# A change to a kernel

A Trainium2 kernel in Tile. Each change is traced through the code before it is run; then its result is given, and at the end why.

## The inputs

From the reference program:

~~~python
kernel_name = 'mk_perceiver_d2_seqx_r2_e4c3b0'
~~~

The reference program's inputs, by name, type and shape:

~~~text
x: float32 [1, 512, 512]
ctx_1024: float32 [1, 8192, 512]
mask_BxS2_bk0: bool [1, 8192]
mask_Bx1xSxS2_ik1: int32 [1, 1, 512, 8192]
L0_xattn_Wq: float32 [512, 512]
L0_xattn_bq: float32 [512]
L0_xattn_Wkv: float32 [1024, 512]
L0_xattn_bkv: float32 [1024]
L0_xattn_qn_w: float32 [32]
L0_xattn_qn_b: float32 [32]
L0_xattn_kn_w: float32 [32]
L0_xattn_kn_b: float32 [32]
L0_xattn_Wo: float32 [512, 512]
L0_xattn_bo: float32 [512]
L0_attn_w_qkv: float32 [512, 1536]
L0_attn_b_qkv: float32 [1536]
L0_attn_w_out: float32 [512, 512]
L0_attn_b_out: float32 [512]
L0_ffn_router: float32 [512, 8]
L0_ffn_W1: float32 [8, 512, 2048]
L0_ffn_W2: float32 [8, 2048, 512]
L1_xattn_Wq: float32 [512, 512]
L1_xattn_bq: float32 [512]
L1_xattn_Wk: float32 [512, 512]
L1_xattn_bk: float32 [512]
L1_xattn_Wv: float32 [512, 512]
L1_xattn_bv: float32 [512]
L1_xattn_Wo: float32 [512, 512]
L1_xattn_bo: float32 [512]
L1_attn_cantor_coords: float32 [1024]
L1_attn_Wq: float32 [512, 512]
L1_attn_Wk: float32 [512, 512]
L1_attn_Wv: float32 [512, 512]
L1_attn_Wo: float32 [512, 512]
L1_attn_bo: float32 [512]
L1_ffn_Wg: float32 [512, 8]
L1_ffn_W1: float32 [8, 512, 1024]
L1_ffn_W2: float32 [8, 1024, 512]
~~~

## The kernel

This version passes the check below. Parts that the changes do not touch are left out, as marked.

~~~python
import math
from contextlib import ExitStack
from types import SimpleNamespace
import concourse.bass as bass
import concourse.tile as tile
from concourse import mybir
from concourse._compat import with_exitstack
from concourse.masks import make_identity
F32 = mybir.dt.float32
BF16 = mybir.dt.bfloat16
F8 = mybir.dt.float8e4
I32 = mybir.dt.int32
# ... lines 13 to 16 left out
PSUM = bass.MemoryType.PSUM
P = 128
S = 512
D = 512
H = 16
HD = 32
# ... lines 23 to 25 left out
NG = 4
GH = 4
# ... lines 28 to 40 left out
SLOTS = 15
# ... lines 42 to 56 left out
):
# ... lines 58 to 87 left out
    with tile_pool(name="begins", bufs=1) as tmp, tile_pool(name="beginsps", bufs=1, space=PSUM) as tps:
# ... lines 89 to 113 left out
    earlier = const.tile([P, E, E], F32, name="earlier")
# ... lines 115 to 150 left out
    def load(pool, src, shape, tag, bufs=1):
# ... lines 152 to 154 left out
    def power(v):
        nc.scalar.activation(v, v, AF.Ln)
        nc.scalar.activation(v, v, AF.Exp, scale=-0.5)
        return v
    def inverse(to, src):
        nc.scalar.activation(to, src, AF.Ln)
        nc.scalar.activation(to, to, AF.Exp, scale=-1.0)
# ... lines 162 to 165 left out
    def layernorm_t(pool, psum, tag, xnT, off, order=range(NT), after=None):
        xn = pool.tile([P, NT, D], F32, name="xn", tag="xn", bufs=1)
        behind = None
        for i, t in enumerate(order):
            st = stats.pop(t, None)
# ... lines 171 to 188 left out
            if after is not None:
                if behind is not None:
                    after(behind, xn)
                behind = t
        if after is not None:
            after(behind, xn)
# ... lines 195 to 248 left out
    def q_transposed(pool, psum, qn, p):
# ... lines 250 to 256 left out
        qT = pool.tile([P, S], F32, name="qT", tag="qT", bufs=2)
        nc.scalar.copy(qT, tp)
        return qT
    def subtract_max(psum, m, qn, p):
        tp = psum.tile([P, 2, S], F32, name="mtp", tag="sc")
# ... lines 262 to 298 left out
    def attend_group(pool, psum, pacc, qn, kts, keys, values, mask, o_nat):
        def scores(qT, p, kt, w):
            ps = psum.tile([P, 2, S], F32, name="sc", tag="sc")
            m = mask(kt)
            for j in range(2):
                k = keys(kt, p, j)
                r = HR * j
                nc.tensor.matmul(
                    ps[:, j, 0:w], lhsT=k, rhs=qT[r : r + k.shape[0], 0:w],
# ... lines 308 to 313 left out
        def maxima(p, hooks):
            qT = q_transposed(pool, psum, qn, p)
            m = pool.tile([P, 2, S], F32, name="mx", tag="mx", bufs=2)
            for i, (kt, w) in enumerate(kts):
                ps = scores(qT, p, kt, w)
# ... lines 319 to 325 left out
        def weighted(qT, p, hooks):
            acc = pacc.tile([P, S], F32, name="acc", tag="acc")
            def values_of(i, pT):
                kt, w = kts[i]
                for j in range(2):
                    nc.tensor.matmul(
                        acc[HR * j : HR * j + HD + 1, 0:w], lhsT=values(kt, 2 * p + j),
                        rhs=pT[:, j, 0:w], start=(i == 0), stop=(i == len(kts) - 1),
                    )
            last = None
            for i, (kt, w) in enumerate(kts):
                ps = scores(qT, p, kt, w)
                pT = pool.tile([P, 2, S], F32, name="pT", tag="pT", bufs=2)
                nc.scalar.activation(pT[:, :, 0:w], ps[:, :, 0:w], AF.Exp)
                if last is not None:
                    values_of(i - 1, last)
                last = pT
# ... lines 343 to 350 left out
        at = min(4, len(kts) - 1)
        m0 = maxima(0, {})
        m1 = maxima(1, {at: lambda: shifted(m0, 0)})
        weighted(qT2[0], 0, {at: lambda: shifted(m1, 1)})
        weighted(qT2[1], 1, {})
    def key_projection(psum, tag, wk, src, off, n, bias, dst):
        ps = psum.tile([P, 2, n], F32, name="kps", tag=tag)
# ... lines 358 to 366 left out
        ps = psum.tile([P, n, P], F32, name="vps", tag=tag)
# ... lines 368 to 384 left out
    def cross_attention0():
        with ExitStack() as st:
# ... lines 387 to 389 left out
            pacc = st.enter_context(tile_pool(name="c0acc", bufs=1, space=PSUM))
# ... lines 391 to 414 left out
            for g in range(NG):
# ... lines 416 to 420 left out
                for i in range(NCHUNK // 2):
                    ps = psum.tile([P, n, 2 * P], F32, name="kvps", tag="sc")
# ... lines 423 to 470 left out
    def cross_attention1():
        with ExitStack() as st:
# ... lines 473 to 475 left out
            pacc = st.enter_context(tile_pool(name="c1acc", bufs=1, space=PSUM))
# ... lines 477 to 488 left out
            mp = st.enter_context(tile_pool(name="c1m", bufs=2))
            masked = mp.tile([P, NKT, S], F8, name="masked", tag="masked", bufs=1)
            for g in range(NG):
# ... lines 492 to 495 left out
                for i in range(NCHUNK):
                    if g == 0:
                        for k in range(i * TPC, (i + 1) * TPC):
                            mi = mp.tile([P, S], I32, name="mi", tag="mi")
                            nc.gpsimd.dma_start(out=mi, in_=a["mask"][:, k])
                            nc.vector.tensor_scalar(
                                masked[:, k, :], mi, 1.0, None, ALU.is_equal, saturate=False
# ... lines 503 to 516 left out
                attend_group(
# ... lines 518 to 520 left out
                    lambda k: (slice(0, S), masked[:, k, :]), o_nat,
                )
                finish_group(pool, psum, o_nat, wo)
    def tile_list(tmp, psum, counts, bad, tag, out):
# ... lines 525 to 533 left out
        ps = psum.tile([n, 1], F32, name="plc", tag=tag)
        nc.tensor.matmul(ps, lhsT=tri, rhs=some, start=True, stop=True)
# ... lines 536 to 538 left out
        taken = tmp.tile([n, SLOTS], F32, name="taken", tag="taken")
        nc.vector.tensor_scalar(taken, steps[0:n, 0:SLOTS], place, some, ALU.is_equal, ALU.mult)
        yield
        ps = psum.tile([1, SLOTS + 1], F32, name="row", tag=tag)
        nc.tensor.matmul(ps[:, 0:SLOTS], lhsT=begins, rhs=taken, start=True, stop=True)
        nc.tensor.matmul(ps[:, SLOTS : SLOTS + 1], lhsT=ones[0:n, 0:1], rhs=some, start=True, stop=True)
        across = psum.tile([SLOTS, P], F32, name="krp", tag=tag)
        nc.tensor.matmul(across, lhsT=taken, rhs=rows, start=True, stop=True)
# ... lines 547 to 550 left out
        row = tmp.tile([1, SLOTS + 1], F32, name="row", tag="row")
        nc.vector.tensor_copy(row, ps)
        engine = nc.vector if bad is None else nc.gpsimd
# ... lines 554 to 562 left out
    class Banks:
        def __init__(self, st, name):
            self.st, self.name, self.held = st, name, None
            self.again()
        def again(self, bufs=4):
            if self.held is not None:
                self.held.close()
            self.held = self.st.enter_context(ExitStack())
            self.pool = self.held.enter_context(tile_pool(name=self.name, bufs=bufs, space=PSUM))
            return self.pool
    def key_mask(pool, krow):
        t = pool.tile([P, SLOTS * P], BF16, name="kmask", tag="kmask", bufs=1)
# ... lines 575 to 582 left out
    def ctx_slots(pool, irow, bufs=4):
        slots = []
        step = CH // P
        _, index = nc.values_load_multi_w_load_instructions(
# ... lines 587 to 598 left out
    def in_quads(pool, psum, pacc, qT, wo, bv, late, splits=None):
        splits = splits or nc.vector
        count = [0]
        k = SimpleNamespace(ones32=ones[:, 0:HD], most={}, shifts={}, sums={}, o={}, d={}, bufs={"s": 3, "m": 3}, pairs=0, rowwise=False, negs={})
        k.pool, k.tags = psum, "sm"
        def tile_s(shape=(P, S), name="sc", dtype=F32):
            count[0] += 1
            tag = k.tags[count[0] % len(k.tags)]
            return k.pool.tile(list(shape), dtype, name=name, tag=tag, bufs=k.bufs[tag])
        def tile_pair(name):
            if not k.pairs:
                both = [tile_s(name=name) for _ in range(2)]
                return both, None
            t = k.pool.tile([P, 2, S], F32, name=name, tag="w", bufs=k.pairs)
            return [t[:, i, :] for i in range(2)], t
        def subtract(g, h, ps, w=S, start=False, stop=True):
            r = slice(HD * h, HD * h + 3)
            nc.tensor.matmul(ps, lhsT=ones16[r, :], rhs=k.shifts[g][r, 0:w], start=start, stop=stop)
        def shift_of(g):
            neg = k.negs.pop(g, None) or pool.tile([P, GH, NT], F32, name="neg", tag="neg")
# ... lines 619 to 621 left out
            def part(i):
                for h in (2 * i, 2 * i + 1):
                    tp = tile_s(name="mtp")
# ... lines 625 to 634 left out
                    to = mparts[g % 2][:, :, :, i].rearrange("p t h -> p h t")
                    splits.tensor_copy(to, rest)
                    if i < 2:
                        left = pool.tile([P, GH, NT], F32, name=f"left{i}", tag=f"left{i}")
                        splits.tensor_tensor(left, rest, to, ALU.subtract)
                        rest = left
            def rows():
                tb = tile_s((P, S), "stp", BF16)
                for t in range(NT):
                    nc.tensor.transpose(
                        tb[:, t * P : (t + 1) * P], mparts[g % 2][:, t].rearrange("p h r -> p (h r)"), ident16
                    )
                k.shifts[g] = pool.tile([P, S], BF16, name="shift", tag="shift", bufs=NG)
                nc.vector.tensor_copy(k.shifts[g], tb)
            if k.rowwise:
                return [split if k.rowwise == "whole" else top, rows]
            return [lambda: part(0), lambda: (part(1), split()), rows]
        def begin(g):
            k.sums[g] = [pacc.tile([P, S], F32, name=name, tag=name) for name in ("acc", "den")]
        def divided(g, r, d, acc, den):
            inverse(d[:, r], den)
            nc.vector.tensor_tensor(k.o[g][:, r], acc, d[:, r], ALU.mult)
            if bv is not None:
                nc.scalar.activation(k.o[g][:, r], k.o[g][:, r], AF.Identity, bias=bv[:, g : g + 1])
        def finish_part(g, r, acc, den):
            if g not in k.o:
                k.o[g] = late().tile([P, S], F32, name="o", tag="o", bufs=2)
            divided(g, r, late().tile([P, S], F32, name="d", tag="d", bufs=1), acc, den)
        def finish(g, pieces=1):
            if pieces > 1:
                for i in range(pieces):
                    r = slice(i * S // pieces, (i + 1) * S // pieces)
                    finish_part(g, r, k.sums[g][0][:, r], k.sums[g][1][:, r])
                return
            k.o[g] = late().tile([P, S], F32, name="o", tag="o", bufs=2)
            nc.scalar.copy(k.o[g], k.sums[g][0])
            k.d[g] = late().tile([P, S], F32, name="d", tag="d", bufs=1)
            nc.scalar.activation(k.d[g], k.sums[g][1], AF.Ln)
        def quotient(g):
            nc.scalar.activation(k.d[g], k.d[g], AF.Exp, scale=-1.0)
            nc.gpsimd.tensor_tensor(k.o[g], k.o[g], k.d[g], ALU.mult)
            if bv is not None:
                nc.scalar.activation(k.o[g], k.o[g], AF.Identity, bias=bv[:, g : g + 1])
        def outputs(g, tiles):
            both = [(t, ps) for i in range(0, len(tiles), 2) for t, ps in zip(tiles[i : i + 2], tile_pair("ops")[0])]
            if g == NG - 1:
                for t, ps in both:
                    nc.tensor.matmul(ps, lhsT=ident, rhs=x[:, t, :], start=True, stop=False)
            for t, ps in both:
                nc.tensor.matmul(
                    ps, lhsT=k.o[g][:, t * P : (t + 1) * P], rhs=wo()[:, g, :], start=(g < NG - 1), stop=True
                )
                if g == NG - 1:
                    x_from(t, ps)
                else:
                    nc.vector.tensor_tensor(x[:, t, :], x[:, t, :], ps, ALU.add)
        k.tile_s, k.tile_pair, k.subtract, k.shift_of = tile_s, tile_pair, subtract, shift_of
        k.begin, k.finish, k.finish_part, k.outputs, k.quotient = begin, finish, finish_part, outputs, quotient
        return k
    def in_order(order, steps, k):
        shifts = {}
        for step in order.split():
            name, *n = step[0], *[int(v) for v in step[1:].split(".") if v]
            if name == "S":
                g, i = n
                if i == 0:
                    shifts[g] = k.shift_of(g)
                shifts[g][i]()
            elif name == "D":
                k.quotient(*n)
            elif name == "O":
                k.outputs(n[0], range(2 * n[1], 2 * n[1] + 2))
            else:
                steps[name](*n)
    def attend_slots(pool, banks, pacc, kT, vN, qT, krow, wo, bv, late, keys, settle, values, unit, more, early, aside, beside, extra, plan, tail, phase=None):
        k = in_quads(pool, banks.pool, pacc, qT, wo, bv, late, nc.gpsimd)
        k.bufs["s"] = 4
        k.rowwise = True
        tops = k.tops = [pool.tile([P, GH, NT, 6], F32, name=f"tops{i}", tag=f"tops{i}", bufs=1) for i in range(2)]
        for t in tops:
# ... lines 715 to 724 stand in the diff
        part = S - rest
        units = [[(t, c * S, S, c)] for c in range(whole) for t in range(NT)]
        units += [
            [(t, whole * S, rest, whole), (NT - 1, whole * S + t * part, part, whole + t)] for t in range(NT - 1)
        ]
        assert len(units) == n and (NT - 1) * part == rest
        def compare(g, i, h, ps):
            at = 0
            for t, lo, w, _ in units[i]:
                nc.tensor.matmul(
                    ps[:, at : at + w], lhsT=qT[HD * h : HD * (h + 1), g, t * P : (t + 1) * P],
                    rhs=kT[HD * h : HD * (h + 1), g, lo : lo + w], start=True, stop=True,
                )
                at += w
        def take(g, i, h, ps):
            at = 0
            for t, lo, w, to in units[i]:
                masked = pool.tile([P, S], F32, name="masked", tag="masked", bufs=2)
                nc.vector.tensor_tensor_reduce(
                    masked[:, 0:w], ps[:, at : at + w], krow[:, lo : lo + w], 1.0, -BIG, ALU.add, ALU.max,
                    accum_out=tops[g % 2][:, h, t, to : to + 1],
                )
                at += w
        def maxima(g, i):
            tiles = [tile_s() for _ in range(GH)]
            for h in range(GH):
                compare(g, i, h, tiles[h])
            for h in range(GH):
                take(g, i, h, tiles[h])
        made = [min(2, max(0, early - 2 * c)) for c in range(PAIRS)]
        todo = list(range(early, n))
        def keep(make, s):
            make(s)
            made[s // 2] += 1
            if made[s // 2] == 4:
                more()
        coming = [iter(range(n)), iter(range(n))]
        def compares(which):
            for c in which:
                if c in "01":
                    maxima(int(c), next(coming[int(c)]))
        value = lambda: keep(values, todo.pop(0))
        if phase is not None:
            phase(lambda s: keep(keys, s), value, compares)
        for s, which in enumerate(plan.split() if phase is None else ()):
            keep(keys, s)
            compares(which)
            if s == 3:
                aside()
            beside()
        for step in tail.split():
            for c in step:
                if c in "01":
                    compares(c)
                elif c == "s":
                    settle(n - 1)
                elif c == "a":
                    steps = shift_of(0)
                    steps[0]()
                elif c == "b":
                    steps[1]()
                else:
                    value()
            beside()
# ... lines 789 to 823 stand in the diff
        def add_up(g, i, pT):
            engine = nc.gpsimd if g < NG - 1 else nc.vector
            if i % 4 == 0 or g == NG - 1 and i >= (n - 1) // 4 * 4:
                parts[g].append(pT)
                return
            to = parts[g][-1]
            if i % 4 == 1:
                to = late().tile([P, GH, S], F32, name="four", tag="four", bufs=5)
            engine.tensor_tensor(to, parts[g][-1], pT, ALU.add)
            parts[g][-1] = to
        def denominators(g, which, end):
            for j in which:
                if j == 0:
                    dens[g] = k.tile_s(name="den")
                for h in range(GH):
                    nc.tensor.matmul(
                        dens[g][HD * h : HD * (h + 1), :], lhsT=k.ones32, rhs=parts[g][j][:, h, :],
                        start=(j == 0), stop=(j == end - 1),
                    )
            if g < NG - 1:
                d = late().tile([P, S], F32, name="d", tag="d", bufs=1)
                nc.scalar.activation(d, dens[g], AF.Ln)
                dens[g] = d
        def divide(g):
# ... lines 848 to 882 stand in the diff
                    exp(pT, j, w[j][1])
                accumulate(2)
            add_up(g, i, pT)
            if i == n - 1 and g < NG - 1:
                fillers.extend((
                    (at + 3, lambda g=g: denominators(g, range(len(parts[g])), len(parts[g]))),
                    (at + 4, lambda g=g: divide(g)),
                    (at + (13 if g == NG - 2 else 10), lambda g=g: k.outputs(g, (0, 1))),
                    (at + (14 if g == NG - 2 else 11), lambda g=g: k.outputs(g, (2, 3))),
                ))
            behind.append((g, i, pT))
            fillers.sort(key=lambda f: f[0])
            if fillers and fillers[0][0] <= at:
                fillers.pop(0)[1]()
            if g == NG - 1 and i >= n - 2:
                lone = n - (n - 1) // 4 * 4
                whole = (n - 1) // 4
                end = whole + lone
                denominators(g, range(0, whole - 1) if i == n - 2 else range(whole - 1, end - 2), end)
        accumulate(1)
        denominators(NG - 1, range(end - 2, end), end)
        accumulate(1)
        for _, f in fillers:
            f()
        for i in range(2):
            r = slice(i * S // 2, (i + 1) * S // 2)
            k.finish_part(NG - 1, r, k.sums[NG - 1][:, r], dens[NG - 1][:, r])
        k.outputs(NG - 1, range(NT))
    def columns(pool, vector, tag):
        t = pool.tile([P, NG], F32, name=tag, tag=tag, bufs=1)
        nc.gpsimd.dma_start(out=t, in_=vector.rearrange("(g p) -> p g", p=P))
        return t
    biases = {}
    def columns_of(name):
        bq = columns(const, a[f"{name}_bq"], f"{name}_bq")
        nc.gpsimd.tensor_scalar(bq, bq, SCALE, None, ALU.mult)
        bk = padded_columns(const, a[f"{name}_bkT"], f"{name}_bk")
        biases[name] = bq, bk, columns(const, a[f"{name}_bv"], f"{name}_bv")
    def centre(pool, w):
        w = w.rearrange("p c (h d) -> p c h d", d=HD)
        shape = [P, w.shape[1], w.shape[2]]
        m = pool.tile(shape, F32, name="wm", tag=f"wm{shape[1]}_{shape[2]}")
        nc.vector.tensor_reduce(m, w, AX.X, ALU.add)
        nc.vector.tensor_scalar(m, m, 1.0 / HD, None, ALU.mult)
        nc.vector.tensor_tensor(w, w, m.unsqueeze(3).to_broadcast(shape + [HD]), ALU.subtract)
    def cross_slots0():
        with ExitStack() as st:
            pool = st.enter_context(tile_pool(name="f0", bufs=2))
            pacc = st.enter_context(tile_pool(name="f0acc", bufs=1, space=PSUM))
            banks = Banks(st, "f0ps")
            psum = banks.pool
            qT = pool.tile([P, NG, S], F32, name="qTf", tag="qTf", bufs=1)
            kT = pool.tile([P, NG, SLOTS * P], F32, name="kTf", tag="kTf", bufs=1)
            vN = pool.tile([P, SLOTS, D], F32, name="vNf", tag="vNf", bufs=1)
            kv = ExitStack()
            kvp = kv.enter_context(tile_pool(name="f0k", bufs=2))
            qp = kv.enter_context(tile_pool(name="f0q", bufs=2))
            wq = load(qp, a["L0_xattn_WqT"], [P, NC, D], "wq")
            wkv = kvp.tile([P, NG, NC, 2 * P], F32, name="wkvf", tag="wkvf", bufs=1)
            for g in range(NG):
                nc.scalar.dma_start(out=wkv[:, g], in_=a["L0_xattn_WkvT"][:, g])
            bq = bcast(qp, "L0_xattn_bq", D)
            bk = kvp.tile([P, D], F32, name="bkf", tag="bkf", bufs=1)
            nc.sync.dma_start(out=bk, in_=a["L0_xattn_bkv"][0:D].partition_broadcast(P))
            rows = qp.tile([4, GH, HD], F32, name="nrows", tag="nrows", bufs=1)
            for i, name in enumerate(("qn_w", "qn_b", "kn_w", "kn_b")):
                nc.gpsimd.dma_start(
                    out=rows[i : i + 1], in_=a[f"L0_xattn_{name}"].partition_broadcast(GH).unsqueeze(0)
                )
            bv = columns(pool, a["L0_xattn_bkv"][D : 2 * D], "bvC")
            bo = qp.tile([P, D], F32, name="boF", tag="boF", bufs=1)
            counts = qp.tile([P, NKT], F32, name="cnt0", tag="cnt", bufs=1)
            nc.vector.tensor_copy(counts, c8)
            found = []
            for _ in tile_list(qp, psum, counts, None, "s", found):
                pass
            irow, listed, krow_d = found
            slots, more = ctx_slots(kvp, irow, 5)
            for _ in range(4):
                more()
# ... lines 963 to 996 left out
            def turned(t):
# ... lines 998 to 1000 left out
                nc.scalar.activation(
                    qT[:, :, t * P : (t + 1) * P], tp, AF.Identity, scale=qs[:, 0:1], bias=qs[:, 1:2]
# ... lines 1003 to 1024 left out
            def settle(s):
# ... lines 1026 to 1028 left out
                nc.scalar.activation(
                    kT[:, :, s * P : (s + 1) * P], tp, AF.Identity, scale=nw[:, 2:3], bias=nw[:, 3:4]
# ... lines 1031 to 1039 left out
            def scanned():
                for _ in range(32 * (scan.at + 1) // SCANS - 32 * scan.at // SCANS):
                    scan.step(kvp)
                scan.at += 1
# ... lines 1044 to 1075 left out
            def listing():
                if not scan.steps:
                    scan.steps = scan.finish(late(), banks.pool, "m")
                next(scan.steps, None)
            def late():
                if not over:
                    kv.close()
                    over["pool"] = st.enter_context(tile_pool(name="f0w", bufs=2))
                    over["wo"] = load(over["pool"], a["L0_xattn_WoT"], [P, NG, D], "wof")
                return over["pool"]
            attend_slots(
                pool, banks, pacc, kT, vN, qT, krow, lambda: over["wo"], bv, late, keys, settle, values, unit,
# ... lines 1088 to 1097 left out
    def cross_slots1(irow, krow_d, vN):
        with ExitStack() as st:
            pool = st.enter_context(tile_pool(name="f1", bufs=2))
            pacc = st.enter_context(tile_pool(name="f1acc", bufs=1, space=PSUM))
            banks = Banks(st, "f1ps")
            psum = banks.pool
            qT = pool.tile([P, NG, S], F32, name="qTf", tag="qTf", bufs=1)
            kT = pool.tile([P, NG, SLOTS * P], F32, name="kTf", tag="kTf", bufs=1)
# ... lines 1106 to 1121 left out
            for g in range(NG):
# ... lines 1123 to 1128 left out
                nc.scalar.activation(qT[:, g, :], ps, AF.Identity, scale=SCALE, bias=bq[:, g : g + 1])
            def keys(s):
# ... lines 1131 to 1141 left out
                for j, g in enumerate(groups):
                    nc.scalar.activation(
                        kT[:, g, first : first + m * P], ps[:, j].rearrange("p m k -> p (m k)"), AF.Identity,
# ... lines 1145 to 1156 left out
            def late():
                if not over:
                    kv.close()
                    over["pool"] = st.enter_context(tile_pool(name="f1w", bufs=2))
                    over["wo"] = load(over["pool"], a["L1_xattn_WoT"], [P, NG, D], "wof")
                return over["pool"]
            attend_slots(
                pool, banks, pacc, kT, vN, qT, krow, lambda: over["wo"], bv, late, keys, lambda s: None, values, lambda s: None,
                more, AHEAD, lambda: add_bias(bo), lambda: None, [], PLAN1, LATE1,
            )
    class MaskScan:
        def __init__(self, pieces):
# ... lines 1169 to 1171 left out
            self.i = self.at = 0
            self.steps = None
        def step(self, pool):
# ... lines 1175 to 1177 left out
            mi = pool.tile([P, n, S], I32, name="mi8", tag="mi8", bufs=3)
            tc.keep_in_program_order(nc.sync.dma_start(out=mi, in_=a["mask"][:, i * n : (i + 1) * n]))
            to = slice(i * n, (i + 1) * n)
            tc.keep_in_program_order(nc.gpsimd.tensor_scalar(self.first[:, to], mi[:, :, 0], -1.0, None, ALU.mult))
            for j in range(n):
                c = slice(i * n + j, i * n + j + 1)
                square = pool.tile([P, S], F32, name="square", tag="square", bufs=1)
                tc.keep_in_program_order(
                    nc.scalar.activation(
                        square, mi[:, j, :], AF.Square, bias=self.first[:, c], accum_out=self.spread[:, c]
# ... lines 1188 to 1205 left out
    class ValuesAhead:
# ... lines 1207 to 1210 left out
        def load(self):
            self.wv = load(self.pool, a["L1_xattn_WvT"], [P, NG, NC, P], "wva")
            self.slots, self.more = ctx_slots(self.pool, self.irow, 2)
            for _ in range(2):
                self.more()
        def part(self, ps):
            s, j = self.parts.pop(0)
# ... lines 1218 to 1228 left out
        def room(self, i):
            if i < 4:
                self.late = self.pool.tile([P, NT, D], F32, name="gota", tag="wva", bufs=1) if i == 0 else self.late
                return self.late[:, i, :]
            if i % 2 == 0:
                self.late = self.pool.tile([P, 2, D], F32, name="gotb", tag="cslot", bufs=2)
            return self.late[:, i % 2, :]
# ... lines 1236 to 1253 left out
    def project(k, w, xnT, off, to, bias, scale):
        ps = k.tile_s(name="prj")
# ... lines 1256 to 1261 left out
    def self_attention0(pool, ahead=None):
        with ExitStack() as st:
            psum = st.enter_context(tile_pool(name="s0ps", bufs=3, space=PSUM))
            pacc = st.enter_context(tile_pool(name="s0acc", bufs=1, space=PSUM))
            before = pool.tile([P, P], BF16, name="before", tag="before", bufs=1)
# ... lines 1267 to 1280 left out
            qT = pool.tile([P, NG, S], F32, name="qTs", tag="qTs", bufs=1)
            kT = pool.tile([P, NG, S], F32, name="kTs", tag="kTs", bufs=1)
            vN = pool.tile([P, NT, D], F32, name="vNs", tag="vNs", bufs=1)
            k = in_quads(pool, psum, pacc, qT, lambda: wo, bv, lambda: pool)
            k.rowwise = "whole"
            last = []
            def query(g):
                project(k, lambda c: wq[:, c, g * P : (g + 1) * P], xnT, 0, qT[:, g, :], bq[:, g : g + 1], SCALE)
            def key(g):
                project(k, lambda c: wk[:, g, c], xnT, 0, kT[:, g, :], bk[:, g : g + 1], 1.0)
            def value(t):
                ps = k.tile_s(name="vps")
# ... lines 1293 to 1300 left out
            def scores(g, i):
                t = NT - 1 - i
                w = (t + 1) * P
                tiles = [k.tile_s() for _ in range(GH)]
                for h in range(GH):
                    r = slice(HD * h, HD * (h + 1))
                    nc.tensor.matmul(
                        tiles[h][:, 0:w], lhsT=kT[r, g, t * P : (t + 1) * P], rhs=qT[r, g, 0:w],
# ... lines 1309 to 1313 left out
            def maxima(g, t):
                w = S - t * P
                tiles = [k.tile_s() for _ in range(GH)]
                for h in range(GH):
                    r = slice(HD * h, HD * (h + 1))
                    nc.tensor.matmul(
                        tiles[h][:, 0:w], lhsT=qT[r, g, t * P : (t + 1) * P], rhs=kT[r, g, t * P : S],
# ... lines 1321 to 1328 left out
            def sums():
                if not last:
                    return
                g, i, w, pT = last.pop()
# ... lines 1333 to 1335 left out
                for what in range(2):
                    for h in range(GH):
                        nc.tensor.matmul(
                            k.sums[g][what][HD * h : HD * (h + 1), 0:w],
                            lhsT=k.ones32 if what else vN[:, t, g * P + HD * h : g * P + HD * (h + 1)],
                            rhs=pT[:, h, 0:w], start=(i == 0), stop=(i == NT - 1),
                        )
            def weighted(g, i):
                tiles, w = scores(g, i)
                pT = pool.tile([P, GH, S], F32, name="pT", tag="pT", bufs=4)
                for h in range(GH):
                    nc.scalar.activation(pT[:, h, 0:w], tiles[h][:, 0:w], AF.Exp)
                nc.gpsimd.affine_select(
                    out=pT[:, :, w - P : w], in_=pT[:, :, w - P : w], compare_op=ALU.is_ge, fill=0.0,
                    base=0, pattern=[[0, GH], [-1, P]], channel_multiplier=1,
                )
                sums()
                if g < NG - 1:
                    last.append((g, i, w, pT))
                else:
                    pTs[NT - 1 - i] = pT
            def finish(g):
                sums()
                k.finish(g)
            pTs = {}
            def part():
                if ahead is not None:
                    ahead.part(k.tile_s(name="pva"))
            def end(t):
                r = slice(t * P, (t + 1) * P)
                both = [k.tile_s(name=name) for name in ("accq", "denq")]
                for what in range(2):
                    for i in range(t, NT):
                        for h in range(GH):
                            nc.tensor.matmul(
                                both[what][HD * h : HD * (h + 1), 0:P],
                                lhsT=k.ones32 if what else vN[:, i, (NG - 1) * P + HD * h : (NG - 1) * P + HD * (h + 1)],
                                rhs=pTs[i][:, h, r], start=(i == t), stop=(i == NT - 1),
                            )
                k.finish_part(NG - 1, r, *[b[:, 0:P] for b in both])
# ... lines 1376 to 1385 left out
    def self_attention1(pool):
        W = S + 2 * PAD
        with ExitStack() as st:
            psum = st.enter_context(tile_pool(name="s1ps", bufs=3, space=PSUM))
            pacc = st.enter_context(tile_pool(name="s1acc", bufs=1, space=PSUM))
# ... lines 1391 to 1397 left out
            kT = pool.tile([P, NG, W], F32, name="kTw", tag="kTs", bufs=1)
            for t in (xnT, kT):
                nc.gpsimd.memset(t[:, :, 0:PAD], 0.0)
                nc.gpsimd.memset(t[:, :, PAD + S : W], 0.0)
            qT = pool.tile([P, NG, S], F32, name="qTs", tag="qTs", bufs=1)
            vw = pool.tile([P, NW + 1, D], F32, name="vw", tag="vw", bufs=1)
            k = in_quads(pool, psum, pacc, qT, lambda: wo, None, lambda: pool)
            pTs = {}
            def query(g):
                project(k, lambda c: wq[:, c, g * P : (g + 1) * P], xnT, PAD, qT[:, g, :], None, SCALE)
            def key(g):
                project(k, lambda c: wk[:, g, c], xnT, PAD, kT[:, g, PAD : PAD + S], None, 1.0)
            def value(i):
                w = 2 * i
                n = min(P, W - w * BAND)
                ps = k.tile_s(name="vps")
# ... lines 1414 to 1426 left out
            def maxima(g):
                tiles = [k.tile_s() for _ in range(GH)]
                for w in range(NW):
                    for h in range(GH):
                        r = slice(HD * h, HD * (h + 1))
                        nc.tensor.matmul(
                            tiles[h][:, w * BAND : (w + 1) * BAND],
                            lhsT=kT[r, g, w * BAND : w * BAND + P], rhs=qT[r, g, w * BAND : (w + 1) * BAND],
# ... lines 1435 to 1439 left out
            def weighted(g):
                s = k.most[g]
                pTs[g] = pool.tile([P, GH, S], F32, name="pTw", tag="pT", bufs=2)
                tiles = [k.tile_s(name="shf") for _ in range(GH)]
                for h in range(GH):
                    k.subtract(g, h, tiles[h], start=True)
                for h in range(GH):
                    nc.vector.tensor_tensor(s[:, h, :], s[:, h, :], tiles[h], ALU.add)
                    nc.scalar.activation(pTs[g][:, h, :], s[:, h, :], AF.Exp)
            def finish(g):
                k.begin(g)
                acc, den = k.sums[g]
                for w in range(NW):
                    for h in range(GH):
                        nc.tensor.matmul(
                            acc[HD * h : HD * (h + 1), w * BAND : (w + 1) * BAND],
                            lhsT=vw[:, w, g * P + HD * h : g * P + HD * (h + 1)],
                            rhs=pTs[g][:, h, w * BAND : (w + 1) * BAND], start=(w == 0), stop=(w == NW - 1),
                        )
                for h in range(GH):
                    nc.tensor.matmul(
                        den[HD * h : HD * (h + 1), :], lhsT=k.ones32, rhs=pTs[g][:, h, :], start=True, stop=True
# ... lines 1462 to 1469 left out
    def gates_of(pool, ps, softmax_first):
# ... lines 1471 to 1481 left out
        nc.scalar.activation(ex, ex, AF.Exp)
# ... lines 1483 to 1490 left out
        one, other = by.unsqueeze(3).to_broadcast(four), by.unsqueeze(2).to_broadcast(four)
        c1 = pool.tile(four, F32, name="c1", tag="c1", bufs=1)
        c2 = pool.tile(four, F32, name="c2", tag="c2", bufs=1)
        nc.vector.tensor_tensor(c1, other, one, ALU.is_equal)
        nc.vector.tensor_tensor(c1, c1, earlier.unsqueeze(1).to_broadcast(four), ALU.mult)
        nc.vector.tensor_tensor(c2, other, one, ALU.is_gt)
# ... lines 1497 to 1507 left out
        ps = psum.tile([P, P], F32, name="fill", tag="h", bufs=4)
# ... lines 1509 to 1516 left out
        ps = psum.tile([P, NT + 1, E], F32, name="pos", tag="m")
# ... lines 1518 to 1542 left out
        row = pool.tile([P, 2 * E + 1], F32, name="erow", tag="erow", bufs=1)
        for to, of in ((0, number), (E + 1, count)):
            nc.vector.tensor_tensor(cmp, has, of.unsqueeze(1).to_broadcast(sq), ALU.mult)
            nc.vector.tensor_reduce(row[:, to : to + E], cmp, AX.X, ALU.add)
        more = pool.tile([P, E], F32, name="more", tag="more", bufs=1)
# ... lines 1548 to 1564 left out
    def packed_places(keep, pool, psum, place, gate, caps, room, by_dma):
# ... lines 1566 to 1570 left out
        ok, row = t8("ok"), t8("prow")
# ... lines 1572 to 1599 left out
        ps = psum.tile([P, nblk], F32, name="lists", tag="m")
        for k in range(2 * NT):
            at = pool.tile([P, P], F32, name="at1", tag="at1", bufs=2)
            nc.vector.tensor_scalar(at, steps[:, 0:P], inside[:, k : k + 1], None, ALU.is_equal)
            nc.tensor.matmul(ps, lhsT=at, rhs=past[:, k, :], start=(k == 0), stop=(k == 2 * NT - 1))
# ... lines 1605 to 1624 left out
    def ffn(wp, pool, full, w1, w2, ff, layer, act, softmax_first, caps, order, ahead=None):
# ... lines 1626 to 1629 left out
        W = 256
# ... lines 1631 to 1643 left out
        with ExitStack() as st:
            psum = st.enter_context(tile_pool(name="fps", bufs=2, space=PSUM))
            pacc = st.enter_context(tile_pool(name="facc", bufs=1, space=PSUM))
            inner = st.enter_context(tile_pool(name="finner", bufs=2))
            xnT = inner.tile([P, NC, S], F32, name="xnTf", tag="xnTf", bufs=1)
            logits = psum.tile([P, NT, E], F32, name="lps", tag="h", bufs=4)
            def busy(n):
                if ahead is None:
                    fill(psum, n)
                for _ in range(n // 4 if ahead is not None else 0):
# ... lines 1654 to 1670 left out
            _, experts = nc.values_load_multi_w_load_instructions(
# ... lines 1672 to 1702 left out
            def gather():
                k = caps[0]
                at = inner.tile([P, NT, W], F32, name="at", tag="hT", bufs=2)
                one_hot(at[:, :, 0:k], 0, False)
                for i in range(2):
                    ps = psum.tile([P, 2, W], F32, name="gps", tag="m")
                    for j in range(2):
                        c = 2 * i + j
                        for t in range(NT):
                            nc.tensor.matmul(
                                ps[:, j, 0:k], lhsT=xn[:, t, c * P : (c + 1) * P], rhs=at[:, t, 0:k],
# ... lines 1714 to 1775 left out
            def hidden(i):
                if pair and i >= n * by_dma:
                    return hidden_rows(i)
                r, c = divmod(i, n)
                k = caps[r]
                w1, _ = get(i)
# ... lines 1782 to 1793 left out
            def back(i, hT):
                if i >= n * by_dma:
                    return back_rows(i, hT)
                r, c = divmod(i, n)
                k = caps[r]
                _, w2 = get(i)
# ... lines 1800 to 1824 left out
            def store(done):
                if not stored or stored[0][1] > done:
                    return False
                lo, end = stored.pop(0)
# ... lines 1829 to 1831 left out
            def fetch_answers(j):
                for t in range(NT):
                    if ahead is None:
                        got = inner.tile([P, D], F32, name="got", tag="got", bufs=8)
                    else:
                        got = ahead.room(len(late))
# ... lines 1838 to 1841 left out
                    late.append((got, gates[:, j, t : t + 1], t))
            def add_answers():
                while late:
                    got, g, t = late.pop(0)
# ... lines 1846 to 1854 left out
            late, gates, of = [], None, None
            def fetch():
                if blocks:
                    b = blocks.pop(0)
                    waiting.append((b, transposed(b)))
            for _ in range(3):
                fetch()
            def next_tokens(r):
                if r < E:
                    end = total if r == by_dma else starts[r] + caps[r]
                    while waiting and waiting[0][0] * P < end:
                        waiting.pop(0)[1]()
# ... lines 1867 to 1912 left out
        if not full:
# ... lines 1914 to 1925 left out
    def rest(wp, pool, weights, irow, place, gate, xn, n, act, caps):
        with ExitStack() as st:
            psum = st.enter_context(tile_pool(name="rps", bufs=2, space=PSUM))
            pacc = st.enter_context(tile_pool(name="racc", bufs=1, space=PSUM))
            big = st.enter_context(tile_pool(name="rest", bufs=1))
            for r in range(E):
# ... lines 1932 to 1936 left out
                with tc.If(count > caps[r]):
                    _, (expert,) = nc.values_load_multi_w_load_instructions(
# ... lines 1939 to 1943 left out
                    at = big.tile([P, NT, S], F32, name="at2", tag="at2")
                    for t in range(NT):
                        nc.vector.tensor_scalar(at[:, t, 0:k], steps[:, 0:k], off[:, t : t + 1], None, ALU.is_equal)
                    xg = big.tile([P, NC, S], F32, name="xg2", tag="xg2")
                    for c in range(NC):
                        ps = psum.tile([P, S], F32, name="gps2", tag="m")
                        for t in range(NT):
                            nc.tensor.matmul(
                                ps[:, 0:k], lhsT=xn[:, t, c * P : (c + 1) * P], rhs=at[:, t, 0:k],
# ... lines 1953 to 1955 left out
                    for t in range(NT):
                        nc.vector.tensor_scalar(at[:, t, 0:k], at[:, t, 0:k], gate[:, t, r : r + 1], None, ALU.mult)
# ... lines 1958 to 1978 left out
                    for b in range(0, k, P):
                        m = min(P, k - b)
                        rows = []
                        for src, name in ((yT, "yb2"), (at, "gb2")):
# ... lines 1983 to 2009 left out
    def self_and_ffn(name, attend, full, *of_ffn, **ahead):
        with ExitStack() as st:
# ... lines 2012 to 2014 left out
            with tile_pool(name=f"{name}f", bufs=2) as pool:
                ffn(wp, pool, full, *of_ffn, **ahead)
    scans = {}
    def rest_of_layer0(full=False, **ahead):
        self_and_ffn(
            "l0", self_attention0, full, a["L0_ffn_W1"], a["L0_ffn_W2"], 2048, 0, silu, False,
            CAPS0, tuple(reversed(range(NT))), **ahead,
        )
    def rest_of_layer1(full=False):
        self_and_ffn(
            "l1", self_attention1, full, a["L1_ffn_W1"], a["L1_ffn_W2"], 1024, 1,
# ... lines 2026 to 2036 left out
    irow1, _, krow1 = scans[0].list
# ... lines 2038 to 2047 left out
    n = nc.values_load(
        worst, min_val=0, max_val=2 * NKT,
        skip_runtime_bounds_check_because="a count of at most NKT, or that and NKT",
# ... lines 2051 to 2084 left out
def _band():
# ... lines 2086 to 2088 left out
    for i in range(S):
        np.add.at(count[i], np.clip(i + off, 0, S - 1), 1.0)
    band = np.full((P, S), -BIG)
# ... lines 2092 to 2151 left out
~~~

## The check

Each version is built for the chip and then run in the instruction-level simulator with its race detector on. The run must end, and the outputs must be finite and agree with the reference within bounds. A version can fail by a data race, a semaphore race, a deadlock, NaN or inf, wrong values, a read of memory that it has not written, or a refusal by the build. The simulator fills memory that was never written with NaN and refuses most reads of bytes that still belong to an earlier tile. Tile gives a tile its slot at its first write; tiles of one tag take their slots in the order in which the code first writes them, while other ready work may be reordered; a deadlock over slots is found when the kernel is built.

## Change 1, to the kernel above

~~~diff
--- before.py
+++ after.py
@@ -715,10 +715,10 @@
             nc.gpsimd.memset(t, -BIG)
         tile_s, subtract, shift_of = k.tile_s, k.subtract, k.shift_of
         n = SLOTS
-        def score(g, i, h, ps, stop):
+        def score(g, i, h, ps, q=slice(0, S)):
             nc.tensor.matmul(
-                ps, lhsT=kT[HD * h : HD * (h + 1), g, i * P : (i + 1) * P], rhs=qT[HD * h : HD * (h + 1), g, :],
-                start=True, stop=stop,
+                ps, lhsT=kT[HD * h : HD * (h + 1), g, i * P : (i + 1) * P], rhs=qT[HD * h : HD * (h + 1), g, q],
+                start=True, stop=False,
             )
         whole = n * P // S
         rest = n * P - whole * S
@@ -789,35 +789,31 @@
         assert not todo and next(coming[0], None) is None
         lead = next(coming[1])
         kmask = key_mask(pool, krow)
-        def divide_banks(pairs):
+        def divide_banks(pairs, single):
             k.pairs, k.tags = pairs, "m"
-            k.bufs["m"] = 7 - 2 * pairs
-            k.pool = banks.again(k.bufs["m"])
-        def without(g, i, h, ps):
+            k.bufs["m"] = single
+            k.pool = banks.again(single)
+        def without(g, i, h, ps, q=slice(0, S)):
             r = slice(HD * h, HD * h + 4)
             nc.tensor.matmul(
-                ps, lhsT=kmask[r, i * P : (i + 1) * P], rhs=k.shifts[g][r, :], start=False, stop=True
+                ps, lhsT=kmask[r, i * P : (i + 1) * P], rhs=k.shifts[g][r, q], start=False, stop=True
             )
-        divide_banks(2)
+        divide_banks(0, 4)
         fillers = list(enumerate(extra, 2))
         parts, dens = {g: [] for g in range(NG)}, {}
         behind = []
-        def accumulate(lag, halves=(0, 1)):
+        def accumulate(lag):
             if len(behind) < lag:
                 return
-            g, i, pT = behind[0]
-            r = slice(halves[0] * S // 2, (halves[-1] + 1) * S // 2)
-            if i == 0 and halves[0] == 0:
+            g, i, pT = behind.pop(0)
+            if i == 0:
                 k.sums[g] = pacc.tile([P, S], F32, name="acc", tag="acc")
             for h in range(GH):
                 nc.tensor.matmul(
-                    k.sums[g][HD * h : HD * (h + 1), r],
+                    k.sums[g][HD * h : HD * (h + 1), :],
                     lhsT=vN[:, i, g * P + HD * h : g * P + HD * (h + 1)],
-                    rhs=pT[:, h, r], start=(i == 0 and halves[0] == 0), stop=(i == n - 1 and halves[-1] == 1),
+                    rhs=pT[:, h, :], start=(i == 0), stop=(i == n - 1),
                 )
-            if halves[-1] == 0:
-                return
-            behind.pop(0)
             if i == n - 1 and g < NG - 1:
                 k.o[g] = late().tile([P, S], F32, name="o", tag="o", bufs=2)
                 nc.scalar.copy(k.o[g], k.sums[g])
@@ -848,35 +844,63 @@
             nc.scalar.activation(dens[g], dens[g], AF.Exp, scale=-1.0)
             nc.gpsimd.tensor_tensor(k.o[g], k.o[g], dens[g], ALU.mult)
             nc.gpsimd.tensor_scalar(k.o[g], k.o[g], bv[:, g : g + 1], None, ALU.add)
-        def exp(pT, j, both):
-            nc.scalar.activation(pT[:, 2 * j : 2 * j + 2, :], both, AF.Exp)
+        def exp(pT, j, both, q=slice(0, S)):
+            nc.scalar.activation(pT[:, 2 * j : 2 * j + 2, q], both, AF.Exp)
+        full = NG * n - n - lead
+        pTs = {}
+        def half_scores(at, j, q):
+            if j == 0 and q == 0:
+                pTs[at] = late().tile([P, GH, S], F32, name="pT", tag="pT", bufs=5)
+            g, i = divmod(at, n)
+            cols = slice(q * S // 2, (q + 1) * S // 2)
+            w = k.pool.tile([P, 2, S // 2], F32, name="sc", tag="h", bufs=3)
+            for h in range(2):
+                score(g, i, 2 * j + h, w[:, h, :], cols)
+            def close():
+                for h in range(2):
+                    without(g, i, 2 * j + h, w[:, h, :], cols)
+                exp(pTs[at], j, w, cols)
+            return close
+        def two_maxima(at, j):
+            mg, mi = divmod(at + n + lead, n)
+            m = [k.tile_s(name="scm") for _ in range(2)]
+            for h in range(2):
+                compare(mg, mi, 2 * j + h, m[h])
+            return lambda: [take(mg, mi, 2 * j + h, m[h]) for h in range(2)]
+        def rows_phase(at):
+            if at >= 0:
+                a = half_scores(at, 1, 0)
+                taken = two_maxima(at, 0)
+                a()
+                taken()
+                b = half_scores(at, 1, 1)
+            if at + 1 < full:
+                c = half_scores(at + 1, 0, 0)
+            if at >= 0:
+                b()
+            if at + 1 < full:
+                taken = two_maxima(at + 1, 1)
+                c()
+                taken()
+                half_scores(at + 1, 0, 1)()
+        rows_phase(-1)
         for at in range(NG * n):
             g, i = divmod(at, n)
             mg, mi = divmod(at + n + lead, n)
-            pT = late().tile([P, GH, S], F32, name="pT", tag="pT", bufs=5)
-            if mg < NG:
-                for j in range(2):
-                    w, both = k.tile_pair("sc")
-                    m = [k.tile_s(name="scm") for _ in range(2)]
-                    for h in range(2):
-                        score(g, i, 2 * j + h, w[h], False)
-                    for h in range(2):
-                        compare(mg, mi, 2 * (1 - j) + h, m[h])
-                    for h in range(2):
-                        without(g, i, 2 * j + h, w[h])
-                    exp(pT, j, both)
-                    for h in range(2):
-                        take(mg, mi, 2 * (1 - j) + h, m[h])
-                    accumulate(1, (j,))
+            if at < full:
+                rows_phase(at)
+                pT = pTs.pop(at)
+                accumulate(1)
                 if mi == n - 1:
                     for j, f in zip((1, 3), shift_of(mg)):
                         fillers.append((at + j, f))
             else:
-                if k.pairs == 2:
-                    divide_banks(3)
+                if at == full:
+                    divide_banks(3, 1)
+                pT = late().tile([P, GH, S], F32, name="pT", tag="pT", bufs=5)
                 w = [k.tile_pair("sc") for _ in range(2)]
                 for h in range(GH):
-                    score(g, i, h, w[h // 2][0][h % 2], False)
+                    score(g, i, h, w[h // 2][0][h % 2])
                 for h in range(GH):
                     without(g, i, h, w[h // 2][0][h % 2])
                 for j in range(2):
~~~

### Trace

**Step 1. The hunks.**
- `score`: loses `stop`, gains a query range `q`. It always passes `start=True, stop=False`. It reads `kT` and `qT`.
- `divide_banks(pairs, single)` sets tag "m" to `single` slots. `without` gains `q`. The first call becomes `divide_banks(0, 4)`.
- `accumulate(lag)`: one matmul per head over 512 columns; the halves are gone. It writes the "acc" bank.
- `exp` gains a column range on `pT`.
- `half_scores`: new PSUM tile `[P, 2, S // 2]`, tag "h", 3 slots; `pTs` holds the "pT" tiles.
- `two_maxima`: two "m" tiles with `compare`, and later `take`.
- `rows_phase`: a software pipeline running one tile ahead.
- Main loop: branches on `at < full`, and calls `divide_banks(3, 1)` at `at == full`.

**Step 2. PSUM space.** The first phase has "m" with 4 banks, "h" with 3 (2 x 256 x 4 = 2048 bytes, exactly one bank each) and "acc" with 1. The sum is 8 of 8. The last phase has "w" with 3 tiles of 2 banks (6), "m" with 1 and "acc" with 1, again 8. It fits.

**Step 3. Does `tile_pair` still work with `k.pairs == 0`?** `outputs` takes `tile_pair("ops")[0]`. With `not k.pairs` it gets a list of two `tile_s` tiles, each a full bank of tag "m". No caller in the first phase uses the second return value, because `half_scores` allocates from `k.pool` directly. That closes.

**Step 4. The loop bounds.** `n = 15`, so `full = 60 - 15 - lead = 45 - lead`. The old test was `mg < NG`, that is at + 15 + lead < 60, which is the same bound. `rows_phase(-1)` runs only its second part: scores for tile 0, j=0 and q=0; maxima for tile 0, j=1; then q=1. `rows_phase(0)` gives tile 0 its j=1 halves and its maxima for j=0, then the first work for tile 1. At `at = full - 1` the tests `at + 1 < full` skip the lookahead. Each tile thus gets all four (j, q) quarters, and each maxima unit gets both head pairs before `shift_of(mg)` is registered in its own iteration. The indices are sound.

**Step 5. Can the slots of "h" deadlock?** For a middle trip the order is: a opened, a closed, b opened, c opened, b closed, c closed, then the last tile opened and closed. At most two are open at once against 3 slots. Tag "m" has two maxima tiles open against 4 slots, and `taken()` drains each pair before the next pair opens. No cycle appears here.

**Step 6. "pT" slots.** The first write of `pTs[at + 1]` is the exp in `c()`, while tile `at` awaits `add_up` and `accumulate`. Tiles with i%4 == 0 are kept until the following `add_up`. That leaves roughly three live tiles of 5, and all readers come earlier in program order or need no later slot. The tile with `at == full` is made in the else branch after all earlier ones. This closes.

**Step 7. Are the shifts there one tile earlier?** Group mg's last maxima fall at `at = 15mg - 1 - lead`, and its `rows` filler is due three iterations later, at 15mg + 2 - lead. For groups 1 and 2 the first `without` is now in `rows_phase(15mg - 1)`, so the filler must have run by iteration 15mg - 2. That needs lead of at least 4, where before 3 sufficed, and no delay from other fillers. The plan strings that set `lead` are left out, so this cannot be decided. A miss would be a missing key in `k.shifts` at build time.

**Step 8. The accumulation flags inside one "h" bank.** In `half_scores`:

`w = k.pool.tile([P, 2, S // 2], F32, name="sc", tag="h", bufs=3)`

`for h in range(2): score(g, i, 2 * j + h, w[:, h, :], cols)`

and later, in `close`, `without(g, i, 2 * j + h, w[:, h, :], cols)` with `start=False`.

Tile `w` is one 2 KiB bank; `w[:, 0, :]` is bytes 0-1023 and `w[:, 1, :]` is bytes 1024-2047. Each score has 128 stationary columns, so it writes all four quadrants. The question is whether the second `start=True` leaves the first half's state intact.

The Trainium skill's PSUM page states that a first-flagged matmul clears the written bits of the whole 2 KiB bank on every quadrant it writes, leaving the data, and that an unflagged matmul overwrites where the bit is clear.

**Step 9. By hand, at = 0, j = 0, q = 0.**
- score head 0, columns 0-255 of the bank: all bits cleared, then bits 0-255 set; data = s0.
- score head 1, columns 256-511, `start=True`: bits 0-511 cleared, then 256-511 set; data = s1.
- without head 0, `start=False`, columns 0-255: the bits are clear, so s0 is overwritten by the mask and shift term alone.
- without head 1: bits 256-511 are set, so it adds correctly.

For each even head, `exp` therefore reads only the mask and shift term.

**Step 10. Does any order rescue it?** It would need `without` for head 0 ahead of the score for head 1. The code writes both scores first, and in a phase with `two_maxima` between them the separation is wider still. PE matmuls complete in issue order. The same pattern repeats for each j, q and tile up to `full - 1`. The old first phase gave each head of a pair its own bank (`[P, 2, S]`), so its two starts never met; the else branch still does. The old halved `accumulate` started its bank only once.

**Step 11. What shape does the damage take?** With the score lost, pT for an even head is exp(-max) for every listed key and 0 for masked ones. Numerator and denominator both carry exp(-max), so the quotient is the plain mean of the values over the keys. For modest maxima this is finite and the denominator is not zero, so no NaN follows. Every written element of the tile is defined, so no unwritten read occurs. Heads 0 and 2 of groups 0, 1 and most of 2 lose their attention weights in both cross layers, since both call `attend_slots`.

**Step 12. The rest.** `accumulate` with `start=(i == 0)` per head writes one quadrant per head (32 columns at 32h), so the clears stay apart. `without` on `kmask[r, ...]` and `shifts[g][r, q]` has matching row counts. `exp(pTs[at], j, w, cols)` has shapes [P, 2, 256] on both sides. Nothing further fails.

**Step 13. Weighing.** The bank clear of steps 8-10 is certain on the written order. The filler timing of step 7 is only possible and rests on unseen lines. Forecast: the run ends with finite but wrong outputs.

Verdict before the run: it gives wrong values (chance of passing: 4 in 100).

### Result

The version failed with a data race.

~~~text
PsumBankConflict: PSUM bank conflict (core 0): PE WRITE(sc_1555) and the earlier PE WRITE(sc_1555) both use PSUM bank 1, partitions 0-31, and nothing orders them: the earlier instruction is PE instruction #332 and engine PE is only synchronized with PE instructions through #319. PSUM collision: two Tensor Engine matmuls from different row tiles (stationary operands at SBUF partitions 0 and 32, tiling mode 32x128) write the same PSUM bank quadrant (partitions 0-127 and 0-127) without ordering. The PE array runs different row tiles of one tiling mode concurrently; on trn2 this is NRT error 1004 (PSUM_COLLISION) at 4 or more fp32 columns per matmul and silently wrong sums at 1-2 columns.
Prior Instruction I-1556 :  PE Matmult out=[dt.float32@sc_1555_set:[[512, 128], [1, 256]]] in=[dt.float32@qTf_194_set:[[2048, 32], [1, 256]], dt.float32@kTf_195_set:[[7680, 32], [1, 128]]] start_tensor_calc=True stop_tensor_calc=False tile_size=(32, 128) tile_position=(0, 0) 
Current Instruction I-1557 :  PE Matmult out=[dt.float32@sc_1555_set+256:[[512, 128], [1, 256]]] in=[dt.float32@qTf_194_set+65536:[[2048, 32], [1, 256]], dt.float32@kTf_195_set+245760:[[7680, 32], [1, 128]]] start_tensor_calc=True stop_tensor_calc=False tile_size=(32, 128) tile_position=(32, 0) 
~~~

## Trying a fix

I-1556 and I-1557 are the two `score` calls of one `half_scores`. They read `qTf` and `kTf` at partitions 0 and 32, tile positions (0, 0) and (32, 0), and write columns 0-255 and 256-511 of sc_1555, both in bank 1. The change set this off with `w = k.pool.tile([P, 2, S // 2], ...)`: two heads share 2 x 256 x 4 = 2048 bytes, one bank. Queue order does not separate different row tiles there. Both `without` calls mix row tiles likewise, and the second start also clears the first head's bits, as steps 8 and 9 found. This repair keeps one head per bank and the 4 + 3 + 1 bank budget. Splitting each pair by head instead of by query half does both; two banks per quarter would not fit.

~~~diff
--- before.py
+++ after.py
@@ -853,12 +853,10 @@
                 pTs[at] = late().tile([P, GH, S], F32, name="pT", tag="pT", bufs=5)
             g, i = divmod(at, n)
-            cols = slice(q * S // 2, (q + 1) * S // 2)
-            w = k.pool.tile([P, 2, S // 2], F32, name="sc", tag="h", bufs=3)
-            for h in range(2):
-                score(g, i, 2 * j + h, w[:, h, :], cols)
+            h = 2 * j + q
+            w = k.pool.tile([P, S], F32, name="sc", tag="h", bufs=3)
+            score(g, i, h, w)
             def close():
-                for h in range(2):
-                    without(g, i, 2 * j + h, w[:, h, :], cols)
-                exp(pTs[at], j, w, cols)
+                without(g, i, h, w)
+                nc.scalar.activation(pTs[at][:, h, :], w, AF.Exp)
             return close
         def two_maxima(at, j):
~~~

Each "h" bank now receives one start from one head and one addition on the same row tile, which closes both the collision and the bit clear. The four (j, q) calls cover heads 0 to 3 at full width, so `pT` is completely written. Tile counts, first-write order and the total of 8 banks stay as they were. The run reached simulated instructions, so the build likely accepted the slots and shift timing. A hidden race or value fault later remains possible. Chance of passing: 88 in 100.

The patched version passed the check.

The run confirms that one head per bank closes the collision and that the outputs agree; the patched version was not run on a chip. The patch cures the fault and adds no ordering of its own. It gives up the split by query halves: the quarters are now single heads, and the `q` ranges of `score`, `without` and `exp` stay at their defaults. The one-tile lookahead and the new bank split remain. The printed else branch and `two_maxima` already give each head its own bank.

## Why change 1 failed

The rule is in the message and in the Trainium skill's PSUM page: two unordered TensorE writes from different row tiles of one tiling mode into one bank and quadrant raise error 1004 at four or more columns. Here there are 256, so a chip would be harmed too. Disjoint columns do not help, since a collision goes by bank and quadrant. Before the change the `[P, 2, S]` pair tile gave each head 512 columns, a bank of its own.

The same packing also loses the even head's scores through the second `start=True`, which clears the whole bank's bits; the run stopped before showing it.

The trace in hindsight. Step 10's "PE matmuls complete in issue order" holds, and its finding that the written order does not rescue the flags stands. Completion order does not make two row tiles safe in one bank, and the trace never asked that question. Step 8 noted the shared bank and the four quadrants but not the row position. The printed slice `kT[HD * h : HD * (h + 1), ...]` gives starts 0 and 32 for one `w`, enough to see the collision before the run. Step 12's "Nothing further fails" is thus false, and so is step 13's forecast that the run ends with finite but wrong outputs: it stopped at the collision.

Steps 8 and 9 stand as a second fault; no run showed it by itself. The patched version lacks it, with one head per bank.

Step 7 left the shift timing open. The patched version keeps that timing and passed, so no key of `k.shifts` was missing.

Step 11's claim that no NaN follows holds only under its own condition of modest maxima: exp of an unopposed shift could overflow, and its size was not checked. Its "exp(-max) for every listed key" is otherwise what the overwrite would give in a tile below `full`. Its plain mean holds for groups 0 and 1 alone: group 2 would mix such tiles with tiles from `full` on, which keep their scores, so its quotient would not be the plain mean.

Step 5's count of at most two open "h" tiles holds: they are b and c.

To carry over. When a change packs outputs of several matmuls with K below 128 into one PSUM bank, check the start partition of each stationary operand: writes from different row tiles of one tiling mode to the same quadrants need different banks, or a wait or an explicit drain between them, however disjoint their columns. Each `start=True` also clears the whole bank's bits on the quadrants it writes, which loses the sum of any group still open there.
